# Finer interleaving of the per-batch attention step: query projections issued one bank at a time, key splits handed over in halves, row copies and layer-norm work moved within the step on ScalarE, VectorE and TensorE

A Trainium2 kernel in raw Bass, reviewed for correctness before it was run.

## The reference

~~~python
import numpy as np
import jax
import jax.numpy as jnp
def _softmax(x, axis=-1):
    return jax.nn.softmax(x, axis=axis)
def _gelu(x):
    return jax.nn.gelu(x, approximate=True)
def _silu(x):
    return jax.nn.silu(x)
def _sigmoid(x):
    return jax.nn.sigmoid(x)
def _layernorm(x, axis=-1, eps=1e-05):
    m = jnp.mean(x, axis=axis, keepdims=True)
    v = jnp.var(x, axis=axis, keepdims=True)
    return (x - m) / jnp.sqrt(v + eps)
def _scatter_add(tgt, idx, src, axis=0):
    return tgt.at[idx].add(src)
def _segment_sum(src, seg, n):
    return jax.ops.segment_sum(src, seg, n)
kernel_name = 'mk_flamingo_gated_d1_seqx_r4_0554d2'
def setup_inputs(seed: int=0):
    np.random.seed(seed)
    _w = jnp.asarray
    def _rec_inputs():
        import jax
        import jax.numpy as jnp
        _rk = jax.random.key(seed)
        x = 7.22e-05 + 1 * jax.random.normal(jax.random.fold_in(_rk, 1), (8, 256, 256), jnp.float32)
        _lenS = 256 - jax.random.randint(jax.random.fold_in(_rk, 7), (8,), 0, max(1, 256 // 4) + 1, jnp.int32)
        _lenS2 = 120 - jax.random.randint(jax.random.fold_in(_rk, 8), (8,), 0, max(1, 120 // 4) + 1, jnp.int32)
        _ctx_768P = jax.random.normal(jax.random.fold_in(_rk, 11), (8, 16, 192), jnp.float32)
        _ctx_768c = jax.random.dirichlet(jax.random.fold_in(_rk, 511), 0.3 * jnp.ones((16,), jnp.float32), (8, 120))
        _ctx_768t = jnp.einsum('bsk,bkd->bsd', _ctx_768c, _ctx_768P)
        _ctx_768t = _ctx_768t * jax.lax.rsqrt(jnp.mean(jnp.square(_ctx_768t)) + 1e-12) * 0.953939
        ctx_768 = 2.09791e-05 + 1.00001 * (_ctx_768t + 0.3 * jax.random.normal(jax.random.fold_in(_rk, 611), (8, 120, 192), jnp.float32))
        _g = jax.random.normal(jax.random.fold_in(_rk, 9001), (2, 1), jnp.float32)
        _g = jnp.sign(_g) * jnp.maximum(jnp.abs(_g), 1.0) + (_g == 0) * 1.0
        g_xattn = _g[0]
        g_ffn = _g[1]
        return (x, ctx_768, g_xattn, g_ffn)
    x, ctx_768, g_xattn, g_ffn = _rec_inputs()
    def _L0_xattn_setup():
        import jax, jax.numpy as jnp
        import numpy as np
        HEADS = 8
        DIM_HEAD = 64
        SCALE = DIM_HEAD ** (-0.5)
        key = jax.random.key(seed)
        ks = jax.random.split(key, 7)
        b, n, m = (4, 512, 256)
        qd, cd, inner = (256, 192, HEADS * DIM_HEAD)
        s = lambda fan_in: 1.0 / np.sqrt(fan_in)
        return {'x': jax.random.normal(ks[0], (b, n, qd), jnp.float32), 'context': jax.random.normal(ks[1], (b, m, cd), jnp.float32), 'Wq': jax.random.normal(ks[2], (qd, inner), jnp.float32) * s(qd), 'Wk': jax.random.normal(ks[3], (cd, inner), jnp.float32) * s(cd), 'Wv': jax.random.normal(ks[4], (cd, inner), jnp.float32) * s(cd), 'Wout': jax.random.normal(ks[5], (inner, qd), jnp.float32) * s(inner), 'bout': jax.random.normal(ks[6], (qd,), jnp.float32) * 0.01}
    _L0_xattn_all = _L0_xattn_setup()
    _L0_xattn_in = {k: v for k, v in _L0_xattn_all.items() if k in ('Wq', 'Wk', 'Wv', 'Wout', 'bout')}
    del _L0_xattn_all
    def _L0_ffn_setup():
        import jax, jax.numpy as jnp
        import numpy as np
        B, S, H = (4, 512, 256)
        D = 512
        E = 8
        K = 2
        key = jax.random.key(seed)
        ks = jax.random.split(key, 8)
        w = lambda k, shape: jax.random.normal(k, shape, jnp.float32) * 0.02
        return {'hidden_states': jax.random.normal(ks[0], (B, S, H), jnp.float32), 'gate_w': w(ks[1], (H, E)), 'w_gate': w(ks[2], (E, H, D)), 'w_up': w(ks[3], (E, H, D)), 'w_down': w(ks[4], (E, D, H)), 'ws_gate': w(ks[5], (H, D)), 'ws_up': w(ks[6], (H, D)), 'ws_down': w(ks[7], (D, H))}
    _L0_ffn_all = _L0_ffn_setup()
    _L0_ffn_in = {k: v for k, v in _L0_ffn_all.items() if k in ('gate_w', 'w_gate', 'w_up', 'w_down', 'ws_gate', 'ws_up', 'ws_down')}
    del _L0_ffn_all
    return {'x': x, 'ctx_768': ctx_768, 'g_xattn': g_xattn, 'g_ffn': g_ffn, 'L0_xattn_Wq': _L0_xattn_in['Wq'], 'L0_xattn_Wk': _L0_xattn_in['Wk'], 'L0_xattn_Wv': _L0_xattn_in['Wv'], 'L0_xattn_Wout': _L0_xattn_in['Wout'], 'L0_xattn_bout': _L0_xattn_in['bout'], 'L0_ffn_gate_w': _L0_ffn_in['gate_w'], 'L0_ffn_w_gate': _L0_ffn_in['w_gate'], 'L0_ffn_w_up': _L0_ffn_in['w_up'], 'L0_ffn_w_down': _L0_ffn_in['w_down'], 'L0_ffn_ws_gate': _L0_ffn_in['ws_gate'], 'L0_ffn_ws_up': _L0_ffn_in['ws_up'], 'L0_ffn_ws_down': _L0_ffn_in['ws_down']}
def reference(x, ctx_768, g_xattn, g_ffn, L0_xattn_Wq, L0_xattn_Wk, L0_xattn_Wv, L0_xattn_Wout, L0_xattn_bout, L0_ffn_gate_w, L0_ffn_w_gate, L0_ffn_w_up, L0_ffn_w_down, L0_ffn_ws_gate, L0_ffn_ws_up, L0_ffn_ws_down):
    import jax
    import jax.numpy as jnp
    def _L0_xattn_ref(x, context, Wq, Wk, Wv, Wout, bout):
        import jax, jax.numpy as jnp
        import numpy as np
        HEADS = 8
        DIM_HEAD = 64
        SCALE = DIM_HEAD ** (-0.5)
        b, n, _ = x.shape
        m = context.shape[1]
        q = (x @ Wq).reshape(b, n, HEADS, DIM_HEAD)
        k = (context @ Wk).reshape(b, m, HEADS, DIM_HEAD)
        v = (context @ Wv).reshape(b, m, HEADS, DIM_HEAD)
        sim = jnp.einsum('bihd,bjhd->bhij', q, k) * SCALE
        attn = jax.nn.softmax(sim, axis=-1)
        out = jnp.einsum('bhij,bjhd->bihd', attn, v).reshape(b, n, HEADS * DIM_HEAD)
        return out @ Wout + bout
    def _L0_ffn_ref(hidden_states, gate_w, w_gate, w_up, w_down, ws_gate, ws_up, ws_down):
        import jax, jax.numpy as jnp
        import numpy as np
        B, S, H = (4, 512, 256)
        D = 512
        E = 8
        K = 2
        b, s, h = hidden_states.shape
        x = hidden_states.reshape(-1, h)
        scores = jax.nn.softmax(x @ gate_w, axis=-1)
        topk_w, topk_idx = jax.lax.top_k(scores, K)
        topk_w = topk_w / (jnp.sum(topk_w, axis=-1, keepdims=True) + 1e-20)
        onehot = jax.nn.one_hot(topk_idx, E, dtype=x.dtype)
        w_per_expert = jnp.einsum('nke,nk->ne', onehot, topk_w)
        y = jnp.zeros_like(x)
        for e in range(E):
            hid = jax.nn.silu(x @ w_gate[e]) * (x @ w_up[e])
            y = y + w_per_expert[:, e:e + 1] * (hid @ w_down[e])
        shared = jax.nn.silu(x @ ws_gate) * (x @ ws_up) @ ws_down
        return (y + shared).reshape(b, s, h)
    x = x + jnp.tanh(g_xattn[0]) * _L0_xattn_ref(_layernorm(x, axis=-1), ctx_768, L0_xattn_Wq, L0_xattn_Wk, L0_xattn_Wv, L0_xattn_Wout, L0_xattn_bout)
    x = x + jnp.tanh(g_ffn[0]) * _L0_ffn_ref(_layernorm(x, axis=-1), L0_ffn_gate_w, L0_ffn_w_gate, L0_ffn_w_up, L0_ffn_w_down, L0_ffn_ws_gate, L0_ffn_ws_up, L0_ffn_ws_down)
    return x
_drawn_inputs = setup_inputs
def setup_inputs(seed=0):
    import zlib
    import numpy as np
    out = dict(_drawn_inputs(seed))
    spreads = {}
    factors = {'L0_xattn_bout': 7.648,
     'L0_ffn_gate_w': 4.405,
     'L0_ffn_w_gate': 3.856,
     'L0_ffn_w_up': 3.81,
     'L0_ffn_w_down': 3.815,
     'L0_ffn_ws_gate': 2.75,
     'L0_ffn_ws_up': 2.699,
     'L0_ffn_ws_down': 2.715}
    for name, (base, spread) in spreads.items():
        noise = np.random.default_rng([zlib.crc32(name.encode()), seed]).standard_normal(out[name].shape)
        drawn = base * np.exp(spread * noise) if base else spread * noise
        out[name] = jnp.asarray(drawn.astype(out[name].dtype))
    for name, factor in factors.items():
        out[name] = (out[name] * factor).astype(out[name].dtype)
    return out
~~~

## The kernel before

This version passed the check below.

Parts that the change does not touch are left out, as marked.

~~~python
from contextlib import ExitStack
import concourse.bass as bass
from concourse import mybir
F32 = mybir.dt.float32
F32R = mybir.dt.float32r
U32 = mybir.dt.uint32
I32 = mybir.dt.int32
ALU = mybir.AluOpType
ACT = mybir.ActivationFunctionType
AX = mybir.AxisListType
P = 128
HEADS = 8
DH = 64
PAIRS = HEADS // 2
EPS = 1e-5
HI, LO = 0, 1
PASSES = ((HI, HI), (HI, LO), (LO, HI))
def build(nc, x, ctx_in, g_xattn, g_ffn, wq, wk, wv, wo, bout, gate_w, w_gate, w_up, w_down,
          ws_gate, ws_up, ws_down, out):
    B, S, H = x.shape
    _, M, C = ctx_in.shape
    INNER = HEADS * DH
    KT = H // P
    CT = 2
    CP = C // CT
    QT = S // P
    MT = INNER // P
    T = B * QT
    SCALE = DH ** -0.5
    N = B * S
    E, _, D = w_gate.shape
    KD = D // P
    TOP = 2
    R = QT * P
    SHARED = N // R
    ROUTED = N * TOP // R + E - 1
    TILES = SHARED + ROUTED
    SLOT_STEPS = 2 + 2 * 4
    LAST_PAIR = TILES // 2 * 2 - 2
    CUTS = SHARED - 2
    RW = H + 2
    IDC, WC = H, H + 1
    GW = 2 * KT * D
    RAW = GW + KD * H
    EARLY = 6
    xg = nc.dram_tensor("xg", (ROUTED * R, RW), F32, kind="Internal").ap()
    es = ExitStack()
    early = ExitStack()
    with es:
        def sb(name, shape, dt=F32):
            return es.enter_context(nc.sbuf_tensor(name, shape, dt))
        def sb_attn(name, shape, dt=F32):
            return early.enter_context(nc.sbuf_tensor(name, shape, dt))
        def sem(name):
            return es.enter_context(nc.semaphore(name))
        psum = es.enter_context(nc.psum_tensor("psum", [P, 8, 512], F32))
        SCORES = [psum[:, 0:2], psum[:, 2:4]]
        TURNED = [psum[:, 6:8], psum[:, 4:6]]
        BA0, BA1, BB0, BB1, BC0, BC1, BD, BE = (psum[:, n] for n in range(8))
        GATE, UP = [psum[:, 0], psum[:, 2]], [psum[:, 1], psum[:, 3]]
        YB, TXB = [psum[:, 4, 0:H], psum[:, 5, 0:H]], psum[:, 6]
# ... lines 62 to 147 left out
        zero_ready = sem("zero_ready")
        tanh_ready = sem("tanh_ready")
        bias_ready = sem("bias_ready")
        whi_ready = sem("whi_ready")
        wlo_ready = sem("wlo_ready")
        stat_step = sem("stat_step")
        stat_ready = sem("stat_ready")
        stat_passed = sem("stat_passed")
        var_passed = sem("var_passed")
        rstd_step = sem("rstd_step")
        rstd_ready = sem("rstd_ready")
        xn_ready = sem("xn_ready")
        ctx_ready = sem("ctx_ready")
        biased = sem("biased")
        xT_done, xT_hi, xT_lo = sem("xT_done"), sem("xT_hi"), sem("xT_lo")
        cT_done, cT_hi, cT_lo = sem("cT_done"), sem("cT_hi"), sem("cT_lo")
        q_done, q_hi, q_lo = sem("q_done"), sem("q_hi"), sem("q_lo")
        k_done, k_hi, k_lo = sem("k_done"), sem("k_hi"), sem("k_lo")
        v_done, v_hi, v_lo = sem("v_done"), sem("v_hi"), sem("v_lo")
        s_done = sem("s_done")
        max_ready, sub_ready, exp_ready = sem("max_ready"), sem("sub_ready"), sem("exp_ready")
        den_ready, rden_ready, norm_ready = sem("den_ready"), sem("rden_ready"), sem("norm_ready")
        p_done, p_hi, p_lo = sem("p_done"), sem("p_hi"), sem("p_lo")
        o_done, o_hi, o_lo = sem("o_done"), sem("o_hi"), sem("o_lo")
        y_done, y_added = sem("y_done"), sem("y_added")
# ... lines 173 to 187 left out
        xn2_ready, row0_ready, row1_ready = sem("xn2_ready"), sem("row0_ready"), sem("row1_ready")
        x2_done, x2_hi, x2_lo = sem("x2_done"), sem("x2_hi"), sem("x2_lo")
        l_done, l_ready = sem("l_done"), sem("l_ready")
        route_step = sem("route_step")
# ... lines 192 to 203 left out
        def f32(ap):
            return ap.bitcast(F32)
        def flat(ap):
            return ap.rearrange("p a b -> p (a b)")
        def key_sums(r):
            return psum[r, 2:4, 0:4 * M].rearrange("p c (n k) -> p c n k", k=M)
        def keys(r, part, a):
            return kz[r, part, :, :, a].rearrange("p (c m) n k -> p c (m n) k", c=2)
        def group_raw(e, g):
# ... lines 213 to 216 left out
            return w[:, GW + (g - 2) * n:GW + (g - 1) * n].rearrange("p (a n) -> p a n", n=H)
        def group_split(g, part):
            return (wgu[g] if g < 2 else wdn[g - 2])[:, part]
        def expert(eng, t):
# ... lines 221 to 244 left out
        def is_last(b):
            return isinstance(b, int) and b == B
        def more_context(g):
            return not isinstance(g, int) or g + 1 < B // 2
        def over_batches(eng, step, before_last=None):
# ... lines 250 to 354 left out
        def _(pool):
# ... lines 356 to 363 left out
            def prepare(n):
                pool.wait_ge(stat_ready, n + 1)
                pool.sem_inc(var_passed, 1)
                nc.gpsimd.tensor_scalar(vare[:], mv[:, :, 1], EPS, None, ALU.add).then_inc(rstd_step, 1)
                pool.wait_ge(rstd_step, n + 1)
                nc.gpsimd.tensor_tensor(rstd[:], vare[:], half[:], ALU.pow).then_inc(rstd_ready, 1)
            def prepare2(n):
                pool.wait_ge(stat2_ready, n + 1)
                pool.sem_inc(pool_passed, 1)
                nc.gpsimd.tensor_scalar(vare2[:], mv2[:, :, 1], EPS, None, ALU.add).then_inc(rstd2_step, 1)
                pool.wait_ge(rstd2_step, n + 1)
                nc.gpsimd.tensor_tensor(rstd2[:], vare2[:], half[:], ALU.pow).then_inc(rstd2_ready, 1)
            def keep_rows(n):
                pool.wait_ge(xn2_ready, n + 1)
                nc.gpsimd.tensor_copy(xr[1][:, bass.ds(n * QT, QT), 0:H], xn2[:]).then_inc(row1_ready, 1)
            def normalise(b, j):
                pool.wait_ge(rden_ready, QT * b + j + 1)
                nc.gpsimd.tensor_tensor(prob[:, j], prob[:, j], rden[:, j].unsqueeze(2).to_broadcast([P, HEADS, M]),
                                        ALU.mult).then_inc(norm_ready, 1)
            def add_bias(b):
                pool.wait_ge(xn_ready, b + 1)
                r = rows[:, bass.ds(b * QT, QT)]
                nc.gpsimd.tensor_tensor(r, r, bias[:].unsqueeze(1).to_broadcast([P, QT, H]),
                                        ALU.add).then_inc(biased, 1)
            def step(b, odd, g):
                if has(b - 2):
                    prepare2(b - 2)
# ... lines 391 to 417 left out
            pool.wait_ge(tanh_ready, 1)
            nc.gpsimd.tensor_scalar(bias[:], bias[:], tg[:, 0:1], None, ALU.mult).then_inc(bias_ready, 1)
            pool.wait_ge(bias_ready, 1)
            over_batches(pool, step)
            split_low_shared = [group_raw(E, g) for g in range(4)]
            for g in (1, 2):
                pool.wait_ge(w_hi[g], 1)
                nc.gpsimd.tensor_tensor(group_split(g, LO), split_low_shared[g], f32(group_split(g, HI)),
                                        ALU.subtract).then_inc(w_lo[g], 1)
            pool.wait_ge(wlo_ready, 4)
            for k in range(TOP):
# ... lines 429 to 435 left out
            for n, d in enumerate((1, 2, 4, 8)):
                dst = cum[n % 2]
                nc.gpsimd.tensor_copy(dst[:, 0:d], src[:, 0:d]).then_inc(slot_step, 1)
                nc.gpsimd.tensor_tensor(dst[:, d:T], src[:, d:T], src[:, 0:T - d], ALU.add).then_inc(slot_step, 1)
                slot_steps += 2
                pool.wait_ge(slot_step, slot_steps)
                src = dst
            nc.gpsimd.tensor_tensor(slot[:], src[:], total[:], ALU.subtract).then_inc(slot_step, 1)
            pool.wait_ge(slot_step, slot_steps + 1)
            nc.gpsimd.tensor_tensor(slot[:], slot[:], inside[:], ALU.add).then_inc(slot_step, 1)
            top1, top2, part, scale = (small[n][:] for n in (0, 1, 4, 6))
            pool.wait_ge(sum_ready, 1)
            nc.gpsimd.tensor_scalar(scale, part, tg[:, 1:2], None, ALU.mult).then_inc(weight_ready, 1)
            pool.wait_ge(weight_ready, 1)
            nc.gpsimd.tensor_tensor(xr[0][:, :, WC], top1, scale, ALU.mult).then_inc(weight_ready, 1)
            nc.gpsimd.tensor_tensor(xr[1][:, :, WC], top2, scale, ALU.mult).then_inc(weight_ready, 1)
            pool.wait_ge(weight_ready, 3)
            pool.wait_ge(id_ready, TOP)
# ... lines 454 to 461 left out
            def split_low(number, g, e):
                pool.wait_ge(w_hi[g], number)
                nc.gpsimd.tensor_tensor(group_split(g, LO), group_raw(e, g), f32(group_split(g, HI)),
                                        ALU.subtract).then_inc(w_lo[g], 1)
            def copy_meta(t, p):
                pool.wait_ge(x_loaded[p], (t // 2 + 1) * 16 if isinstance(t, int) else t * 8 + (16 - 8 * p))
                pool.sem_inc(pool_passed, 1)
                nc.gpsimd.tensor_copy(meta[:, p], xin[:, p, :, IDC:RW]).then_inc(meta_ready, 1)
            def tile(t, p, routed):
# ... lines 471 to 481 left out
                for j in range(QT):
                    pool.indirect_dma_start(
                        out=out, out_offset=bass.IndirectOffsetOnAxis(ap=meta[:, p, j, 0:1].bitcast(U32), axis=0),
                        in_=ys[:, p, j], in_offset=None, compute_op=ALU.add).then_inc(s_added, 16)
            pool.wait_ge(etab_ready, 1)
            for e in range(E):
# ... lines 488 to 493 left out
            for n in range(2):
                pool.wait_ge(s_stored[n], 16 * (SHARED // 2))
            tile(SHARED, 0, lambda d: d >= 0)
            tile(SHARED + 1, 1, lambda d: True)
            with pool.Fori(SHARED // 2 + 1, LAST_PAIR // 2) as u:
                for p in range(2):
                    tile(u * 2 + p, p, lambda d: True)
            for t in range(LAST_PAIR, TILES):
                tile(t, t % 2, lambda d: True)
        @block.scalar
        def _(act):
            def matrix_high(n):
                w, part = ((wq_s, P), (wk_s, CP), (wv_s, CP), (wo_s, P))[n]
                act.wait_ge(s_w[n], 16)
                nc.scalar.copy(w[:, HI].rearrange("p k n -> p (k n)"), wstage[0:part, n]).then_inc(whi_ready, 1)
            def transposed(n):
                act.wait_ge(xT_done, n + 1)
                nc.scalar.copy(xT[:, HI].rearrange("p k s -> p (k s)"), BC1).then_inc(xT_hi, 1)
            def transposed_context(n):
                act.wait_ge(cT_done, n + 1)
                nc.scalar.copy(cT[:, HI].rearrange("p k s -> p (k s)"), BC1[0:CP, 0:CT * 2 * M]).then_inc(cT_hi, 1)
            def projected(n):
                for i, bank in enumerate((BA0, BA1)):
                    act.wait_ge(q_done, 2 * n + i + 1)
                    nc.scalar.mul(qT[:, HI, 2 * i:2 * i + 2].rearrange("p k s -> p (k s)"), bank, SCALE) \
                        .then_inc(q_hi, 1)
            def projected_keys(n):
                act.wait_ge(k_done, n + 1)
                act.wait_ge(zero_ready, 1)
                for a in range(2):
                    r = slice(a * DH, (a + 1) * DH)
                    i = nc.scalar.copy(keys(r, HI, a), key_sums(r))
                i.then_inc(k_hi, 1)
            def exp(b, j):
                act.wait_ge(max_ready, QT * b + j + 1)
                sc = SCORES[j][:, :, 0:4 * M].rearrange("p c (h k) -> p c h k", k=M)
                for h in range(HEADS):
                    i = nc.scalar.activation(prob[:, j, h], sc[:, h // 4, h % 4], ACT.Exp, bias=mx[:, j, h:h + 1],
                                             accum_out=den[:, j, h:h + 1])
                i.then_inc(exp_ready, 1)
            def values(b):
                act.wait_ge(v_done, b + 1)
                act.wait_ge(zero_ready, 2)
                v = vz[:, HI].rearrange("p (g a) (c d) -> p g (a c) d", a=2, c=2)[:, :, 0:4:3]
                nc.scalar.copy(v, BE[0:M].rearrange("p (g a d) -> p g a d", g=PAIRS, a=2)).then_inc(v_hi, 1)
            def turned(b):
                for i in range(2):
                    act.wait_ge(p_done, 2 * b + i + 1)
                    nc.scalar.copy(pT[:, HI, 4 * i:4 * i + 4].rearrange("p (c h) s -> p c (h s)", c=2),
                                   TURNED[i][0:M]).then_inc(p_hi, 1)
            def attended(b, i):
                act.wait_ge(o_done, 2 * b + i + 1)
                nc.scalar.copy(oT[:, HI, 2 * i:2 * i + 2].rearrange("p k s -> p (k s)"), (BD, BC0)[i]).then_inc(o_hi, 1)
            def normed(n):
                act.wait_ge(xn2_ready, n + 1)
                nc.scalar.copy(xr[0][:, bass.ds(n * QT, QT), 0:H], xn2[:]).then_inc(row0_ready, 1)
                act.wait_ge(x2_done, n + 1)
                nc.scalar.copy(flat(x2T[:, HI]), BC0).then_inc(x2_hi, 1)
            def split_high(t, g, e):
                nc.scalar.copy(group_split(g, HI), group_raw(e, g)).then_inc(w_hi[g], 1)
            def rows_high(t, p):
                act.wait_ge(tx_done, t + 1)
                nc.scalar.copy(flat(tx[p][:, HI]), TXB).then_inc(tx_hi, 1)
            def step(b, odd, g):
                if has(b - 1):
                    turned(b - 1)
                if has(b + 1):
                    transposed(b + 1)
                if has(b):
                    exp(b, 0)
                if has(b - 1):
                    attended(b - 1, 0)
                    attended(b - 1, 1)
                if is_last(b):
                    rows_high(0, 0)
                if odd and more_context(g):
                    transposed_context(g + 1)
                if has(b):
                    exp(b, 1)
                    values(b)
                if has(b + 1):
                    projected(b + 1)
                if has(b - 2):
                    normed(b - 2)
                if odd and more_context(g):
                    projected_keys(g + 1)
            def shared_high():
                act.wait_ge(s_raw[E], 48)
                for g in range(4):
                    split_high(0, g, E)
            matrix_high(0)
            transposed(0)
            matrix_high(1)
            transposed_context(0)
            act.wait_ge(s_g, 32)
            nc.scalar.activation(tg[:], gx[:], ACT.Tanh).then_inc(tanh_ready, 1)
            projected(0)
            matrix_high(2)
            projected_keys(0)
            matrix_high(3)
            act.wait_ge(s_gw, 16)
            nc.scalar.copy(gw_s[:, HI], gw_raw[:]).then_inc(gw_hi, 1)
            over_batches(act, step, shared_high)
            def silu(t, h):
                act.wait_ge(gu_done, t * 2 + h + 1)
                nc.scalar.activation(hid[:, h], GATE[h], ACT.Silu).then_inc(silu_ready, 1)
            def hidden_high(t, h):
                act.wait_ge(h_ready, t * 2 + h + 1)
                nc.scalar.copy(flat(hs[h][:, HI]), hid[:, h]).then_inc(h_hi, 1)
            silu(0, 0)
            hidden_high(0, 0)
            silu(0, 1)
            normed(B - 1)
            hidden_high(0, 1)
            def tile(t, p, routed):
                e1 = expert(act, t + 1) if exists(t + 1) and routed(1) else None
                e2 = expert(act, t + 2) if exists(t + 2) and routed(2) else None
                late = isinstance(t, int) and t == SHARED - 1
                if exists(t + 1) and not late:
                    rows_high(t + 1, 1 - p)
                begun = isinstance(t, int) and t == 0
                if begun:
                    act.wait_ge(shifted, 1)
                    nc.scalar.activation(score[:], shift[:], ACT.Exp).then_inc(expd, 1)
                else:
                    silu(t, 1)
                if isinstance(t, int) and t == 1:
                    act.wait_ge(prefix_done, 1)
                    nc.scalar.copy(flat(inside[:]), BE[:, 0:T * E])
                    nc.scalar.copy(flat(total[:]), BE[:, T * E:2 * T * E]).then_inc(counts_ready, 1)
                if e1 is not None:
                    split_high(t + 1, 1, e1)
                if not begun:
                    hidden_high(t, 1)
                if e1 is not None:
                    act.wait_ge(d_done, t * 2 + 1)
                    split_high(t + 1, 2, e1)
                if late:
# ... lines 632 to 637 left out
                if e1 is not None:
                    act.wait_ge(d_done, t * 2 + 2)
                    split_high(t + 1, 3, e1)
            def all_weights():
                act.wait_ge(etab_ready, 1)
                for e in range(E):
                    act.wait_ge(s_raw[e], 48)
            over_tiles(act, tile, all_weights)
        @block.vector
        def _(dve):
            def low(dst, src, hi, done):
                nc.vector.tensor_tensor(dst, src, hi, ALU.subtract).then_inc(done, 1)
            def matrix_low(n):
                w, part = ((wq_s, P), (wk_s, CP), (wv_s, CP), (wo_s, P))[n]
                dve.wait_ge(whi_ready, n + 1)
                low(flat(w[:, LO]), wstage[0:part, n], flat(f32(w[:, HI])), wlo_ready)
            def statistics(n):
                for j in range(QT):
                    nc.vector.bn_stats(stats[:, j], rows[:, bass.ds(n * QT + j, 1)].squeeze(1)).then_inc(stat_step, 1)
                dve.wait_ge(stat_step, QT * n + QT)
                dve.sem_inc(stat_passed, 1)
                for j in range(QT):
                    i = nc.vector.bn_aggr(mv[:, j], stats[:, j])
                i.then_inc(stat_ready, 1)
            def layer_norm(n):
                dve.wait_ge(stat_ready, n + 1)
                dve.wait_ge(rstd_ready, n + 1)
                dve.wait_ge(xT_done, n)
                for j in range(QT):
                    i = nc.vector.tensor_scalar(xn[:, j], rows[:, bass.ds(n * QT + j, 1)].squeeze(1), mv[:, j, 0:1],
                                                rstd[:, j:j + 1], ALU.subtract, ALU.mult)
                i.then_inc(xn_ready, 1)
            def transposed(n):
                dve.wait_ge(xT_hi, n + 1)
                low(flat(xT[:, LO]), BC1, flat(f32(xT[:, HI])), xT_lo)
            def transposed_context(n):
                dve.wait_ge(cT_hi, n + 1)
                low(flat(cT[:, LO]), BC1[0:CP, 0:CT * 2 * M], flat(f32(cT[:, HI])), cT_lo)
            def projected(n):
                for i, bank in enumerate((BA0, BA1)):
                    dve.wait_ge(q_hi, 2 * n + i + 1)
                    part = slice(2 * i, 2 * i + 2)
                    nc.vector.scalar_tensor_tensor(
                        out=flat(qT[:, LO, part]), in0=bank, scalar=SCALE, in1=flat(f32(qT[:, HI, part])),
                        op0=ALU.mult, op1=ALU.subtract).then_inc(q_lo, 1)
            def projected_keys(n):
                dve.wait_ge(k_hi, n + 1)
                for a in range(2):
                    r = slice(a * DH, (a + 1) * DH)
                    i = nc.vector.tensor_tensor(keys(r, LO, a), key_sums(r), f32(keys(r, HI, a)), ALU.subtract)
                i.then_inc(k_lo, 1)
            def maximum(b, j):
                dve.wait_ge(s_done, QT * b + j + 1)
                sc = SCORES[j][:, :, 0:4 * M].rearrange("p c (h k) -> p c h k", k=M)
                nc.vector.tensor_reduce(mx[:, j].rearrange("p (c h) -> p c h", c=2), sc, AX.X, ALU.max,
                                        negate=True).then_inc(max_ready, 1)
            def denominator(b, j):
                dve.wait_ge(exp_ready, QT * b + j + 1)
                nc.vector.reciprocal(rden[:, j], den[:, j]).then_inc(rden_ready, 1)
            def values(b):
                dve.wait_ge(v_hi, b + 1)
                v = [vz[:, w].rearrange("p (g a) (c d) -> p g (a c) d", a=2, c=2)[:, :, 0:4:3] for w in (HI, LO)]
                low(v[LO], BE[0:M].rearrange("p (g a d) -> p g a d", g=PAIRS, a=2), f32(v[HI]), v_lo)
            def turned(b):
                for i in range(2):
                    dve.wait_ge(p_hi, 2 * b + i + 1)
                    q = [pT[:, w, 4 * i:4 * i + 4].rearrange("p (c h) s -> p c (h s)", c=2) for w in (HI, LO)]
                    low(q[LO], TURNED[i][0:M], f32(q[HI]), p_lo)
            def attended(b):
                for i, bank in enumerate((BD, BC0)):
                    dve.wait_ge(o_hi, 2 * b + i + 1)
                    part = slice(2 * i, 2 * i + 2)
                    low(flat(oT[:, LO, part]), bank, flat(f32(oT[:, HI, part])), o_lo)
            def add(b):
                dve.wait_ge(y_done, b + 1)
                dve.wait_ge(biased, b + 1)
                r = flat(rows[:, bass.ds(b * QT, QT)])
                nc.vector.scalar_tensor_tensor(out=r, in0=BC1, scalar=tg[:, 0:1], in1=r, op0=ALU.mult,
                                               op1=ALU.add).then_inc(y_added, 1)
            def statistics2(n):
                dve.wait_ge(y_added, n + 1)
                dve.sem_inc(stat2_passed, 1)
                for j in range(QT):
                    nc.vector.bn_stats(stats2[:, j], rows[:, bass.ds(n * QT + j, 1)].squeeze(1)).then_inc(stat2_step, 1)
                dve.wait_ge(stat2_step, QT * n + QT)
                dve.sem_inc(stat2_passed, 1)
# ... lines 724 to 733 left out
            def normed(n):
                dve.wait_ge(x2_hi, n + 1)
                low(flat(x2T[:, LO]), BC0, flat(f32(x2T[:, HI])), x2_lo)
            def logits(n):
                dve.wait_ge(l_done, n + 1)
                nc.vector.tensor_copy(logit[:, bass.ds(n * QT, QT)], BC0[:, 0:QT * E].rearrange("p (j e) -> p j e", e=E)) \
                    .then_inc(l_ready, 1)
            def rows_low(t, p):
                dve.wait_ge(tx_hi, t + 1)
                low(flat(tx[p][:, LO]), TXB, flat(f32(tx[p][:, HI])), tx_lo)
            def split_low(number, g, e):
                dve.wait_ge(w_hi[g], number)
                low(group_split(g, LO), group_raw(e, g), f32(group_split(g, HI)), w_lo[g])
            def step(b, odd, g):
                if has(b - 1):
# ... lines 749 to 758 left out
                if has(b - 1):
                    attended(b - 1)
                if is_last(b):
                    rows_low(0, 0)
                if odd and more_context(g):
                    transposed_context(g + 1)
                if has(b + 2):
                    statistics(b + 2)
                if has(b):
                    denominator(b, 1)
                    values(b)
                if has(b + 1):
                    projected(b + 1)
                if has(b - 2):
                    normed(b - 2)
                if odd and more_context(g):
                    projected_keys(g + 1)
                if has(b + 2):
                    layer_norm(b + 2)
                if has(b - 1):
                    add(b - 1)
                    statistics2(b - 1)
                if has(b - 2):
                    logits(b - 2)
            def shared_low():
                split_low(1, 0, E)
                split_low(1, 3, E)
            dve.wait_ge(s_x0, 16)
            statistics(0)
            layer_norm(0)
            matrix_low(0)
            transposed(0)
            matrix_low(1)
            transposed_context(0)
            projected(0)
            dve.wait_ge(s_x, 16)
            statistics(1)
            matrix_low(2)
            projected_keys(0)
            layer_norm(1)
            matrix_low(3)
            dve.wait_ge(gw_hi, 1)
            low(gw_s[:, LO], gw_raw[:], f32(gw_s[:, HI]), gw_lo)
            dve.wait_ge(tanh_ready, 1)
            def hidden(t, h):
                dve.wait_ge(silu_ready, t * 2 + h + 1)
                nc.vector.tensor_tensor(hid[:, h], hid[:, h], UP[h], ALU.mult).then_inc(h_ready, 1)
            def hidden_low(t, h):
                dve.wait_ge(h_hi, t * 2 + h + 1)
                low(flat(hs[h][:, LO]), hid[:, h], flat(f32(hs[h][:, HI])), h_lo)
            over_batches(dve, step, shared_low)
            layer_norm2(B - 1)
# ... lines 811 to 814 left out
            hidden_low(0, 1)
            logits(B - 1)
            steps = [0]
            def then(i):
# ... lines 819 to 821 left out
            V = nc.vector
# ... lines 823 to 826 left out
            then(V.tensor_reduce(s0, logit[:], AX.X, ALU.max))
            V.tensor_tensor(shift[:], logit[:], over_e(s0), ALU.subtract).then_inc(shifted, 1)
            def best(k, src, top):
                then(V.tensor_reduce(top, src[:], AX.X, ALU.max))
# ... lines 831 to 844 left out
            def second_choice():
                then(V.scalar_tensor_tensor(out=rest[:], in0=sel[0][:], scalar=-2.0, in1=score[:], op0=ALU.mult,
                                            op1=ALU.add))
                best(1, rest, s1)
                V.tensor_tensor(mask[:], sel[0][:], sel[1][:], ALU.add).then_inc(mask_ready, 1)
                then(V.tensor_tensor(s2, s0, s1, ALU.add))
                then(V.tensor_scalar(s3, s2, 1e-20, None, ALU.add))
# ... lines 852 to 930 left out
            with dve.Fori(SHARED // 2 + 1, LAST_PAIR // 2) as u:
                for p in range(2):
                    tile(u * 2 + p, p, lambda d: True)
            for t in range(LAST_PAIR, TILES):
                tile(t, t % 2, lambda d: True)
        @block.tensor
        def _(pe):
            pe.wait_ge(ident_ready, 1)
            def transposes(n):
                pe.wait_ge(xn_ready, n + 1)
                if has(n - 2):
                    pe.wait_ge(p_lo, 2 * n - 2)
                for k in range(KT):
                    for j in range(QT):
                        i = nc.tensor.transpose(BC1[:, k * S + j * P:k * S + j * P + P], xn[:, j, k * P:(k + 1) * P],
                                                ident[:])
                i.then_inc(xT_done, 1)
            def context_transposes(g):
                pe.wait_ge(s_c, 16 * g + 16)
                pe.wait_ge(xT_lo, 2 * g + 1)
                for k in range(CT):
                    for n in range(2):
                        i = nc.tensor.transpose(BC1[0:CP, (k * 2 + n) * M:(k * 2 + n + 1) * M],
                                                crow[:, n, k * CP:(k + 1) * CP], ident[0:M, 0:M])
                i.then_inc(cT_done, 1)
            def product(dst, lhs, rhs, ks):
                for n, k in enumerate(ks):
                    for u, (a, c) in enumerate(PASSES):
                        i = nc.tensor.matmul(dst, lhs(a, k), rhs(c, k), start=(n == 0 and u == 0),
                                             stop=(n == len(ks) - 1 and u == 2))
                return i
            def projections(n):
                pe.wait_ge(xT_lo, n + 1)
                if has(n - 1):
                    pe.wait_ge(exp_ready, QT * n - 1)
                pe.wait_ge(wlo_ready, 1)
                for h, bank in enumerate((BA0, BA1)):
                    for m in range(2):
                        mt = 2 * h + m
                        i = product(bank[:, m * S:(m + 1) * S], lambda a, k: wq_s[:, a, k, mt * P:(mt + 1) * P],
                                    lambda a, k: xT[:, a, k], range(KT))
                    i.then_inc(q_done, 1)
            def projected_keys(g):
                pe.wait_ge(cT_lo, g + 1)
                pe.wait_ge(wlo_ready, 2)
                if has(g - 1):
                    pe.wait_ge(exp_ready, 2 * QT * g)
                for m in range(MT):
                    i = product(psum[:, 2 + m // 2, (m % 2) * 2 * M:(m % 2 + 1) * 2 * M],
                                lambda a, k: wk_s[:, a, k, m * P:(m + 1) * P], lambda a, k: cT[:, a, k], range(CT))
                i.then_inc(k_done, 1)
            def scores(b, odd, g):
                pe.wait_ge(q_lo, 2 * b + 2)
                pe.wait_ge(k_lo, g + 1)
                for j in range(QT):
                    for m in range(PAIRS):
                        i = product(SCORES[j][:, m // 2, (m % 2) * 2 * M:(m % 2 + 1) * 2 * M],
                                    lambda a, k: qT[:, a, m, j * P:(j + 1) * P],
                                    lambda a, k: kz[:, a, m, odd].rearrange("p a k -> p (a k)"), (0,))
                    i.then_inc(s_done, 1)
            def values(b, odd):
                if has(b - 1):
                    pe.wait_ge(p_lo, 2 * b)
                pe.wait_ge(wlo_ready, 3)
                product(BE[0:M], lambda a, k: cT[:, a, k, odd * M:(odd + 1) * M], lambda a, k: wv_s[:, a, k], range(CT)) \
                    .then_inc(v_done, 1)
            def turn(b):
# ... lines 998 to 1010 left out
            def attend(b):
                for i, bank in enumerate((BD, BC0)):
                    pe.wait_ge(p_lo, 2 * b + i + 1)
                    for g in range(2):
# ... lines 1015 to 1025 left out
            def transposes2(n):
# ... lines 1027 to 1029 left out
                for k in range(KT):
                    for j in range(QT):
                        i = nc.tensor.transpose(BC0[:, k * S + j * P:k * S + j * P + P], xn2[:, j, k * P:(k + 1) * P],
                                                ident[:])
                i.then_inc(x2_done, 1)
            def logits(n):
                pe.wait_ge(x2_lo, n + 1)
                pe.wait_ge(gw_lo, 1)
# ... lines 1038 to 1052 left out
            def gate_up(t, p, h, routed):
                pe.wait_ge(w_lo[h], cuts(t, routed))
                pe.wait_ge(tx_lo, t + 1)
                if not isinstance(t, int) or t >= 1:
                    pe.wait_ge(h_ready, t * 2 + h - 1)
                for c, bank in ((0, GATE[h]), (1, UP[h])):
                    for m in range(KD // 2):
                        i = product(bank[:, m * R:(m + 1) * R],
                                    lambda a, k: wgu[h][:, a, c * KT + k, m * P:(m + 1) * P],
                                    lambda a, k: tx[p][:, a, k], range(KT))
                i.then_inc(gu_done, 1)
            def step(b, odd, g):
                if has(b - 1):
                    turn(b - 1)
                if has(b):
                    scores(b, odd, g)
                if has(b + 1):
                    transposes(b + 1)
                if has(b - 1):
                    attend(b - 1)
                if is_last(b):
                    rows_in(0, 0)
                if has(b) and has(b - 1):
                    values(b, odd)
                if odd and more_context(g):
                    context_transposes(g + 1)
                if has(b + 1):
                    projections(b + 1)
                if has(b - 2):
                    transposes2(b - 2)
                if odd and more_context(g):
                    projected_keys(g + 1)
                if has(b - 1):
                    project_out(b - 1)
                if is_last(b):
                    gate_up(0, 0, 0, False)
                if has(b - 2):
                    logits(b - 2)
            transposes(0)
            context_transposes(0)
            projections(0)
            projected_keys(0)
            values(0, 0)
            over_batches(pe, step)
            gate_up(0, 0, 1, False)
            transposes2(B - 1)
            logits(B - 1)
            def count_prefixes():
                pe.wait_ge(mask_ready, 1)
                m = mask[:].rearrange("p t e -> p (t e)")
                nc.tensor.matmul(BE[:, 0:T * E], before[:], m, start=True, stop=True)
                nc.tensor.matmul(BE[:, T * E:2 * T * E], ones[:], m, start=True, stop=True).then_inc(prefix_done, 1)
            def down(t, h, routed):
# ... lines 1106 to 1111 left out
                for j in range(QT):
                    for m in range(KD // 2):
                        for u, (a, c) in enumerate(PASSES):
                            i = nc.tensor.matmul(YB[j], hs[h][:, a, m, j * P:(j + 1) * P], wdn[h][:, c, m],
                                                 start=(h == 0 and m == 0 and u == 0),
# ... lines 1117 to 1133 left out
_INS = ['x', 'ctx_768', 'g_xattn', 'g_ffn', 'L0_xattn_Wq', 'L0_xattn_Wk', 'L0_xattn_Wv', 'L0_xattn_Wout',
        'L0_xattn_bout', 'L0_ffn_gate_w', 'L0_ffn_w_gate', 'L0_ffn_w_up', 'L0_ffn_w_down', 'L0_ffn_ws_gate',
        'L0_ffn_ws_up', 'L0_ffn_ws_down']
_OUT = (8, 256, 256)
_SPARE = 256
def kernel(**inputs):
# ... lines 1140 to 1145 left out
    for name in _INS:
        a = _np.ascontiguousarray(inputs[name])
        arrays[f"in_{name}_dram"] = a
        args.append(nc.dram_tensor(f"in_{name}_dram", a.shape, _mybir.dt.from_np(a.dtype), kind="ExternalInput").ap())
    out = nc.dram_tensor("out_dram", (_OUT[0] * _OUT[1] + _SPARE, _OUT[2]), _mybir.dt.float32, kind="ExternalOutput").ap()
# ... lines 1151 to 1154 left out
~~~

## The change

The change shortens the chains between TensorE, ScalarE and VectorE inside one pipelined batch step. The query projection is issued one bank at a time, with the second layer norm's transposes between the two banks, so the evacuating engines always have something ready. The high and low key splits are handed over one 64-partition half at a time, and `k_hi` and `k_lo` now count two per context group. The row copy no longer sits behind `projected(b + 1)`, and VectorE does `add` and `logits` before the next batch's `layer_norm`, because TensorE reuses those banks sooner.

~~~diff
--- before.py
+++ after.py
@@ -156,9 +156,8 @@
         var_passed = sem("var_passed")
         rstd_step = sem("rstd_step")
         rstd_ready = sem("rstd_ready")
         xn_ready = sem("xn_ready")
-        ctx_ready = sem("ctx_ready")
         biased = sem("biased")
         xT_done, xT_hi, xT_lo = sem("xT_done"), sem("xT_hi"), sem("xT_lo")
         cT_done, cT_hi, cT_lo = sem("cT_done"), sem("cT_hi"), sem("cT_lo")
         q_done, q_hi, q_lo = sem("q_done"), sem("q_hi"), sem("q_lo")
@@ -511,20 +510,18 @@
                 nc.scalar.copy(xT[:, HI].rearrange("p k s -> p (k s)"), BC1).then_inc(xT_hi, 1)
             def transposed_context(n):
                 act.wait_ge(cT_done, n + 1)
                 nc.scalar.copy(cT[:, HI].rearrange("p k s -> p (k s)"), BC1[0:CP, 0:CT * 2 * M]).then_inc(cT_hi, 1)
-            def projected(n):
-                for i, bank in enumerate((BA0, BA1)):
-                    act.wait_ge(q_done, 2 * n + i + 1)
-                    nc.scalar.mul(qT[:, HI, 2 * i:2 * i + 2].rearrange("p k s -> p (k s)"), bank, SCALE) \
-                        .then_inc(q_hi, 1)
+            def projected(n, i):
+                act.wait_ge(q_done, 2 * n + i + 1)
+                nc.scalar.mul(qT[:, HI, 2 * i:2 * i + 2].rearrange("p k s -> p (k s)"), (BA0, BA1)[i], SCALE) \
+                    .then_inc(q_hi, 1)
             def projected_keys(n):
                 act.wait_ge(k_done, n + 1)
                 act.wait_ge(zero_ready, 1)
                 for a in range(2):
                     r = slice(a * DH, (a + 1) * DH)
-                    i = nc.scalar.copy(keys(r, HI, a), key_sums(r))
-                i.then_inc(k_hi, 1)
+                    nc.scalar.copy(keys(r, HI, a), key_sums(r)).then_inc(k_hi, 1)
             def exp(b, j):
                 act.wait_ge(max_ready, QT * b + j + 1)
                 sc = SCORES[j][:, :, 0:4 * M].rearrange("p c (h k) -> p c h k", k=M)
                 for h in range(HEADS):
@@ -544,12 +541,13 @@
             def attended(b, i):
                 act.wait_ge(o_done, 2 * b + i + 1)
                 nc.scalar.copy(oT[:, HI, 2 * i:2 * i + 2].rearrange("p k s -> p (k s)"), (BD, BC0)[i]).then_inc(o_hi, 1)
             def normed(n):
+                act.wait_ge(x2_done, n + 1)
+                nc.scalar.copy(flat(x2T[:, HI]), BC0).then_inc(x2_hi, 1)
+            def keep_rows(n):
                 act.wait_ge(xn2_ready, n + 1)
                 nc.scalar.copy(xr[0][:, bass.ds(n * QT, QT), 0:H], xn2[:]).then_inc(row0_ready, 1)
-                act.wait_ge(x2_done, n + 1)
-                nc.scalar.copy(flat(x2T[:, HI]), BC0).then_inc(x2_hi, 1)
             def split_high(t, g, e):
                 nc.scalar.copy(group_split(g, HI), group_raw(e, g)).then_inc(w_hi[g], 1)
             def rows_high(t, p):
                 act.wait_ge(tx_done, t + 1)
@@ -570,12 +568,16 @@
                     transposed_context(g + 1)
                 if has(b):
                     exp(b, 1)
                     values(b)
+                if has(b - 2):
+                    keep_rows(b - 2)
                 if has(b + 1):
-                    projected(b + 1)
+                    projected(b + 1, 0)
                 if has(b - 2):
                     normed(b - 2)
+                if has(b + 1):
+                    projected(b + 1, 1)
                 if odd and more_context(g):
                     projected_keys(g + 1)
             def shared_high():
                 act.wait_ge(s_raw[E], 48)
@@ -586,9 +588,10 @@
             matrix_high(1)
             transposed_context(0)
             act.wait_ge(s_g, 32)
             nc.scalar.activation(tg[:], gx[:], ACT.Tanh).then_inc(tanh_ready, 1)
-            projected(0)
+            projected(0, 0)
+            projected(0, 1)
             matrix_high(2)
             projected_keys(0)
             matrix_high(3)
             act.wait_ge(s_gw, 16)
@@ -602,8 +605,9 @@
                 nc.scalar.copy(flat(hs[h][:, HI]), hid[:, h]).then_inc(h_hi, 1)
             silu(0, 0)
             hidden_high(0, 0)
             silu(0, 1)
+            keep_rows(B - 1)
             normed(B - 1)
             hidden_high(0, 1)
             def tile(t, p, routed):
                 e1 = expert(act, t + 1) if exists(t + 1) and routed(1) else None
@@ -672,21 +676,19 @@
                 low(flat(xT[:, LO]), BC1, flat(f32(xT[:, HI])), xT_lo)
             def transposed_context(n):
                 dve.wait_ge(cT_hi, n + 1)
                 low(flat(cT[:, LO]), BC1[0:CP, 0:CT * 2 * M], flat(f32(cT[:, HI])), cT_lo)
-            def projected(n):
-                for i, bank in enumerate((BA0, BA1)):
-                    dve.wait_ge(q_hi, 2 * n + i + 1)
-                    part = slice(2 * i, 2 * i + 2)
-                    nc.vector.scalar_tensor_tensor(
-                        out=flat(qT[:, LO, part]), in0=bank, scalar=SCALE, in1=flat(f32(qT[:, HI, part])),
-                        op0=ALU.mult, op1=ALU.subtract).then_inc(q_lo, 1)
-            def projected_keys(n):
-                dve.wait_ge(k_hi, n + 1)
-                for a in range(2):
-                    r = slice(a * DH, (a + 1) * DH)
-                    i = nc.vector.tensor_tensor(keys(r, LO, a), key_sums(r), f32(keys(r, HI, a)), ALU.subtract)
-                i.then_inc(k_lo, 1)
+            def projected(n, i):
+                dve.wait_ge(q_hi, 2 * n + i + 1)
+                part = slice(2 * i, 2 * i + 2)
+                nc.vector.scalar_tensor_tensor(
+                    out=flat(qT[:, LO, part]), in0=(BA0, BA1)[i], scalar=SCALE, in1=flat(f32(qT[:, HI, part])),
+                    op0=ALU.mult, op1=ALU.subtract).then_inc(q_lo, 1)
+            def projected_keys(g, a):
+                dve.wait_ge(k_hi, 2 * g + a + 1)
+                r = slice(a * DH, (a + 1) * DH)
+                nc.vector.tensor_tensor(keys(r, LO, a), key_sums(r), f32(keys(r, HI, a)), ALU.subtract) \
+                    .then_inc(k_lo, 1)
             def maximum(b, j):
                 dve.wait_ge(s_done, QT * b + j + 1)
                 sc = SCORES[j][:, :, 0:4 * M].rearrange("p c (h k) -> p c h k", k=M)
                 nc.vector.tensor_reduce(mx[:, j].rearrange("p (c h) -> p c h", c=2), sc, AX.X, ALU.max,
@@ -767,20 +769,25 @@
                 if has(b):
                     denominator(b, 1)
                     values(b)
                 if has(b + 1):
-                    projected(b + 1)
+                    projected(b + 1, 0)
                 if has(b - 2):
                     normed(b - 2)
+                if has(b + 1):
+                    projected(b + 1, 1)
                 if odd and more_context(g):
-                    projected_keys(g + 1)
+                    projected_keys(g + 1, 0)
+                if has(b - 1):
+                    add(b - 1)
+                if odd and more_context(g):
+                    projected_keys(g + 1, 1)
+                if has(b - 2):
+                    logits(b - 2)
+                if has(b - 1):
+                    statistics2(b - 1)
                 if has(b + 2):
                     layer_norm(b + 2)
-                if has(b - 1):
-                    add(b - 1)
-                    statistics2(b - 1)
-                if has(b - 2):
-                    logits(b - 2)
             def shared_low():
                 split_low(1, 0, E)
                 split_low(1, 3, E)
             dve.wait_ge(s_x0, 16)
@@ -789,13 +796,15 @@
             matrix_low(0)
             transposed(0)
             matrix_low(1)
             transposed_context(0)
-            projected(0)
+            projected(0, 0)
+            projected(0, 1)
             dve.wait_ge(s_x, 16)
             statistics(1)
             matrix_low(2)
-            projected_keys(0)
+            projected_keys(0, 0)
+            projected_keys(0, 1)
             layer_norm(1)
             matrix_low(3)
             dve.wait_ge(gw_hi, 1)
             low(gw_s[:, LO], gw_raw[:], f32(gw_s[:, HI]), gw_lo)
@@ -958,19 +967,18 @@
                     for u, (a, c) in enumerate(PASSES):
                         i = nc.tensor.matmul(dst, lhs(a, k), rhs(c, k), start=(n == 0 and u == 0),
                                              stop=(n == len(ks) - 1 and u == 2))
                 return i
-            def projections(n):
+            def projections(n, h):
                 pe.wait_ge(xT_lo, n + 1)
                 if has(n - 1):
                     pe.wait_ge(exp_ready, QT * n - 1)
                 pe.wait_ge(wlo_ready, 1)
-                for h, bank in enumerate((BA0, BA1)):
-                    for m in range(2):
-                        mt = 2 * h + m
-                        i = product(bank[:, m * S:(m + 1) * S], lambda a, k: wq_s[:, a, k, mt * P:(mt + 1) * P],
-                                    lambda a, k: xT[:, a, k], range(KT))
-                    i.then_inc(q_done, 1)
+                for m in range(2):
+                    mt = 2 * h + m
+                    i = product((BA0, BA1)[h][:, m * S:(m + 1) * S], lambda a, k: wq_s[:, a, k, mt * P:(mt + 1) * P],
+                                lambda a, k: xT[:, a, k], range(KT))
+                i.then_inc(q_done, 1)
             def projected_keys(g):
                 pe.wait_ge(cT_lo, g + 1)
                 pe.wait_ge(wlo_ready, 2)
                 if has(g - 1):
@@ -980,9 +988,9 @@
                                 lambda a, k: wk_s[:, a, k, m * P:(m + 1) * P], lambda a, k: cT[:, a, k], range(CT))
                 i.then_inc(k_done, 1)
             def scores(b, odd, g):
                 pe.wait_ge(q_lo, 2 * b + 2)
-                pe.wait_ge(k_lo, g + 1)
+                pe.wait_ge(k_lo, 2 * g + 2)
                 for j in range(QT):
                     for m in range(PAIRS):
                         i = product(SCORES[j][:, m // 2, (m % 2) * 2 * M:(m % 2 + 1) * 2 * M],
                                     lambda a, k: qT[:, a, m, j * P:(j + 1) * P],
@@ -1076,11 +1084,13 @@
                     values(b, odd)
                 if odd and more_context(g):
                     context_transposes(g + 1)
                 if has(b + 1):
-                    projections(b + 1)
+                    projections(b + 1, 0)
                 if has(b - 2):
                     transposes2(b - 2)
+                if has(b + 1):
+                    projections(b + 1, 1)
                 if odd and more_context(g):
                     projected_keys(g + 1)
                 if has(b - 1):
                     project_out(b - 1)
@@ -1089,9 +1099,10 @@
                 if has(b - 2):
                     logits(b - 2)
             transposes(0)
             context_transposes(0)
-            projections(0)
+            projections(0, 0)
+            projections(0, 1)
             projected_keys(0)
             values(0, 0)
             over_batches(pe, step)
             gate_up(0, 0, 1, False)
~~~

## The check

The check is the build for the chip, then a run in the instruction-level simulator with its race detector on. The run must end, and the outputs must be finite and agree with the reference within bounds. The ways it can end:

A. it passes
B. a data race: two accesses to the same memory (SBUF, PSUM or DRAM) that nothing orders, a PSUM bank conflict among them
C. a semaphore race: a wait that different increments can meet, or an increment or clear that is not ordered with a wait and can change what the wait sees
D. deadlock or hang: instructions wait on each other for ever, whether the build finds the cycle, the simulator stops, or the run times out
E. NaN or inf turns up in an output or on the way
F. wrong values: finite, but they differ from the reference by more than the check allows
G. a read of memory that was never written or still holds another tile's data, or an access out of bounds
H. the build refuses the kernel: no space, an operand or instruction that the hardware rules do not allow, or a check of the builder such as low-precision accumulation
I. the chip stops the program with an error

## The review, before the run

**Key semaphores.** ScalarE `projected_keys` now increments `k_hi` once per half, so a group gives 2.
- VectorE waits `2 * g + a + 1`: 1 and 2 for group 0, 7 and 8 for group 3. `k_lo` likewise reaches 2 per group.
- TensorE `scores` waits `2 * g + 2`, which is both halves. Each semaphore has one producing engine working in order.
- An old-unit wait in an unshown line would now pass early. None is visible.

**Key PSUM, banks 2 and 3.** This is the one new concurrency. Before, a single `k_hi` followed both copies. Now VectorE can read `key_sums(0:64)` while ScalarE reads `key_sums(64:128)` in the same two banks.
- The halves are quadrants 0–1 and 2–3. The Trainium skill's page on PSUM says different quadrants of one bank may be accessed together.
- In `kz`, ScalarE writes HI on partitions 64–127 while VectorE reads HI and writes LO on 0–63. These are disjoint.
- A detector that works per whole bank would object, so this place deserves the least trust.

**Reuse of banks 2 and 3.** TensorE `projected_keys(g+1)` waits `exp_ready` at `4(g+1) = 2(b+1)`, so both exps of batch b are done. The next `scores` waits for both low halves. At an odd b, `q_lo >= 2b+2` still leads through ScalarE `projected(b, 1)`, which follows `exp(b-1, 1)`. Safe.

**Query banks 0 and 1.** `q_done`, `q_hi` and `q_lo` keep two increments per batch in bank order. Both calls of `projections(n, h)` repeat the `xT_lo` and `exp_ready` waits. `start` acts in the written bank, so transposes into bank 4 between the calls disturb neither sum.

**Bank 4 (BC0).** All three engines now use the order projection 0, `transposes2`/`normed`, projection 1.
- `transposes2(b-2)` needs `xn2` and the evacuation of `attend(b-1)`. VectorE does both before `projected(b+1, 0)`, so there is no cycle.
- TensorE `logits` still waits `x2_lo`.
- After the loop, `transposes2(B-1)` needs `xn2` from `layer_norm2(B-1)`, which still follows VectorE `logits(B-2)`.

**Bank 5 (BC1).** `add(b-1)` sits between the key halves and waits `y_done`. TensorE reaches `project_out` after `projected_keys`, which needs `cT_lo` and `exp_ready`, not `k_lo`. VectorE cannot block itself. `add` still precedes `logits`, so any bank-release wait on either keeps its meaning.

**Late `layer_norm(b+2)`.**
- `mv` and `rstd` are rewritten only from `statistics(b+3)`, which is later on VectorE. `xn` is protected by `xT_done >= b+2`.

**`logits` before `statistics2`.** At b = 8, TensorE runs `gate_up(0, 0, 0)` before `logits(6)`. It needs `w_lo[0]` from `shared_low`, run before the last step, and `tx_lo` from `rows_low`, earlier in the step. Neither needs `statistics2(7)`.

**`keep_rows` on ScalarE.** It waits only `xn2_ready`. VectorE makes `xn2` before `attended(b-1)`, using Pool's `prepare2` at the head of the Pool step. The copy still precedes `normed`, so `x2_hi` still implies that ScalarE has read `xn2`. `keep_rows(B-1)` and `normed(B-1)` keep the old order.

**Prologue.** TensorE, ScalarE and VectorE all call projection halves 0 and 1. VectorE waits `k_hi` 1 and 2 against two increments.

**Numerics, shapes, build.** Operands, slices and arithmetic are unchanged. `ctx_ready` has no visible use. No buffer is added, and all newly called names are defined before use.

Chances: A 68%, B 17%, C 3%, D 6%, E 1%, F 2%, G 1%, H 1%, I 1%.

Forecast: A

## The result

The version passed the check.

## An earlier try

An earlier version of this change failed with a data race:

~~~text
RaceCondition: Single-core race (core 0)
WRITE(xn2) without proper synchronization with prior op READ(xn2) which is Activation instruction #229, but this WRITE is only synchronized with Activation instructions through #228.
Prior Instruction I-1215 : ACT TensorCopy out=[dt.float32@xr0_set+3096:[[4128, 128], [258, 2], [1, 256]]] in=[dt.float32@xn2_set:[[512, 128], [1, 512]]]  update:S[row0_ready]++1
Current Instruction I-2163 : DVE TensorScalarPtr wait:S[rstd2_ready]>=8 out=[dt.float32@xn2_set:[[512, 128], [1, 256]]] in=[dt.float32@rows_set+3584:[[4096, 128], [1, 256]], dt.float32@mv2_set:[[4, 128], [1, 1]], dt.float32@rstd2_set:[[2, 128], [1, 1]]] op0=AluOpType.subtract reverse0=False op1=AluOpType.mult reverse1=False apply_transpose=False is_tensor_scalar_addr=False is_scalar_tensor_tensor=False is_tensor_tensor_scan=False negate_second_output=False 
~~~

From that version to this one:

~~~diff
--- before.py
+++ after.py
@@ -538,18 +538,20 @@
                     act.wait_ge(p_done, 2 * b + i + 1)
                     nc.scalar.copy(pT[:, HI, 4 * i:4 * i + 4].rearrange("p (c h) s -> p c (h s)", c=2),
                                    TURNED[i][0:M]).then_inc(p_hi, 1)
             def attended(b, i):
                 act.wait_ge(o_done, 2 * b + i + 1)
                 nc.scalar.copy(oT[:, HI, 2 * i:2 * i + 2].rearrange("p k s -> p (k s)"), (BD, BC0)[i]).then_inc(o_hi, 1)
             def normed(n):
                 act.wait_ge(x2_done, n + 1)
                 nc.scalar.copy(flat(x2T[:, HI]), BC0).then_inc(x2_hi, 1)
+            def keep_rows(n):
+                act.wait_ge(xn2_ready, n + 1)
                 nc.scalar.copy(xr[0][:, bass.ds(n * QT, QT), 0:H], xn2[:]).then_inc(row0_ready, 1)
             def split_high(t, g, e):
                 nc.scalar.copy(group_split(g, HI), group_raw(e, g)).then_inc(w_hi[g], 1)
             def rows_high(t, p):
                 act.wait_ge(tx_done, t + 1)
                 nc.scalar.copy(flat(tx[p][:, HI]), TXB).then_inc(tx_hi, 1)
             def step(b, odd, g):
                 if has(b - 1):
                     turned(b - 1)
@@ -561,18 +563,20 @@
                     attended(b - 1, 0)
                     attended(b - 1, 1)
                 if is_last(b):
                     rows_high(0, 0)
                 if odd and more_context(g):
                     transposed_context(g + 1)
                 if has(b):
                     exp(b, 1)
                     values(b)
+                if has(b - 2):
+                    keep_rows(b - 2)
                 if has(b + 1):
                     projected(b + 1, 0)
                 if has(b - 2):
                     normed(b - 2)
                 if has(b + 1):
                     projected(b + 1, 1)
                 if odd and more_context(g):
                     projected_keys(g + 1)
             def shared_high():
@@ -596,18 +600,19 @@
             def silu(t, h):
                 act.wait_ge(gu_done, t * 2 + h + 1)
                 nc.scalar.activation(hid[:, h], GATE[h], ACT.Silu).then_inc(silu_ready, 1)
             def hidden_high(t, h):
                 act.wait_ge(h_ready, t * 2 + h + 1)
                 nc.scalar.copy(flat(hs[h][:, HI]), hid[:, h]).then_inc(h_hi, 1)
             silu(0, 0)
             hidden_high(0, 0)
             silu(0, 1)
+            keep_rows(B - 1)
             normed(B - 1)
             hidden_high(0, 1)
             def tile(t, p, routed):
                 e1 = expert(act, t + 1) if exists(t + 1) and routed(1) else None
                 e2 = expert(act, t + 2) if exists(t + 2) and routed(2) else None
                 late = isinstance(t, int) and t == SHARED - 1
                 if exists(t + 1) and not late:
                     rows_high(t + 1, 1 - p)
                 begun = isinstance(t, int) and t == 0
~~~

## Why

**Row copies and `xn2`: the place an earlier try decided.** VectorE writes `xn2` in `layer_norm2`, and ScalarE reads it in the row copy into `xr[0]`. No line shown makes VectorE wait on `row0_ready`. The order comes from ScalarE's program order.

`keep_rows(b - 2)` stands before `normed(b - 2)`, whose copy ends in `.then_inc(x2_hi, 1)`. VectorE's `normed` does `dve.wait_ge(x2_hi, n + 1)`. A reached `x2_hi` therefore covers the row copy as well.

The earlier try had the row copy after the `x2_hi` copy, and it failed with a race on `xn2`. The read goes to `xr0_set+3096`. A row of `xr[0]` is 258 wide, so 3096 / 258 = 12 = `n * QT`, which gives n = 6. The write reads `rows_set+3584`, which is 3584 / 256 = 14, the first tile of n = 7. It waits `rstd2_ready` at 8, so it is `layer_norm2(B - 1)` after the loop. The tool says VectorE was ordered through ScalarE #228 only, while the row copy was #229. In that code the instruction just before the row copy is the `x2_hi` copy.

**Why the order failed at the tail.** The definition of `has` is left out; here it is taken as "this batch exists". In steps up to b = 6, `projected(b + 1, 1)` followed the row copy on ScalarE, and VectorE waited for its `q_hi`. That would have covered the row copy too. From b = 7 on that call is gone, since there is no batch 8; what VectorE waits on in step 8 before `layer_norm2(6)` is in lines left out, and the report names the write of n = 7. At b = 8 no further step follows. After `normed(6)`, the printed VectorE lines up to `layer_norm2(B - 1)` wait on `y_done`, `biased`, `l_done` and VectorE's own statistics, none of them a later ScalarE instruction. In the present version `x2_hi` covers ScalarE's row copy in every step.

**Key halves.** ScalarE increments `k_hi` once per half. VectorE waits `2 * g + a + 1`, and `scores` waits `k_lo` at `2 * g + 2`. For group 0 these are 1 and 2, then 2; for group 3 they are 7 and 8, then 8. Had `scores` kept `g + 1`, the wait for group 0 would have passed after the lower half, with partitions 64–127 of the low part of `kz` perhaps not yet written (not run).

The new overlap is VectorE reading partitions 0–63 of banks 2 and 3 while ScalarE reads 64–127. In `kz` the two halves are disjoint. The run raised nothing there.

**Query banks.** Each call of `projections(n, h)` gives one `q_done`, so there are still two per batch, in the order BA0, BA1 on all three engines. `transposes2` writes BC0 between them, a different bank, so it cannot clear bits in BA0 or BA1.

**VectorE's new tail.** `layer_norm(b + 2)` moved later. `xn` stays protected by `dve.wait_ge(xT_done, n)`. `add(b - 1)` sits between the key halves and needs `y_done`. On TensorE, `project_out(b - 1)` follows `projected_keys(g + 1)`, whose shown waits do not include `k_lo`. The run ended, so it met no cycle.

**Not settled.** The bodies of `layer_norm2`, `project_out` and the head of `transposes2` are left out, so their further waits are unknown. Whether the detector tracks PSUM by quadrant, or the two halves never overlapped in simulated time, is not shown. No timing is shown, so the gain is open.

## On a chip

The pass does not show the overlapped key-half reads on silicon. The Trainium skill's page on PSUM reports that two engines on different 32-partition quadrants of one bank ran clean on trn2, and the halves 0–63 and 64–127 share no quadrant, so a collision is not expected. This kernel itself has no chip run shown.

## The review in hindsight

The forecast was right. The step that the earlier try bears out is "The copy still precedes `normed`, so `x2_hi` still implies that ScalarE has read `xn2`." The earlier try, with that order reversed, raced on exactly this buffer.

The review gave that point one sentence for the loop and one for the tail, and named the key halves as least trusted. It did not work out that at b = 8 no later ScalarE instruction backs up `x2_hi`, which makes the order of these two copies the only shown protection of ScalarE's read of `xn2` from the write in `layer_norm2(B - 1)`. The statement that VectorE makes `xn2` before `attended(b-1)` is an inference about lines left out, and was given as fact.

The counts for `k_hi`, `k_lo` and the query semaphores were worked with numbers and stand.

## What to carry to other kernels

When instructions on one engine are reordered, list which earlier reads each semaphore increment used to cover for free. A read moved behind the increment is no longer covered by it against the next writer, and a semaphore of its own does not help if no wait of the writer leads back to it, directly or through another engine.
Check the last trip and the code after the loop separately: a later instruction that hides the gap in steady state may not exist there.
When an increment is split into halves, restate every wait on it in the new unit and work the first and last values out.
